# A change to a kernel

A Trainium2 kernel in raw Bass. Each change is traced through the code before it is run; then its result is given, and at the end why.

## The inputs

From the reference program:

~~~python
kernel_name = 'mk_adaln_d1_jaxref_r4_3e8f2e'
~~~

The reference program's inputs, by name, type and shape:

~~~text
L0_attn_x: float32 [4, 512, 512]
L0_attn_Wxproj: float32 [257, 512]
L0_attn_Winproj: float32 [128, 512]
L0_attn_Woutproj: float32 [512, 128]
L0_attn_conv_w: float32 [512, 1, 4]
L0_attn_conv_b: float32 [512]
L0_attn_A_log: float32 [128]
L0_attn_D: float32 [512]
L0_ffn_w_router: float32 [2, 512]
L0_ffn_w_fc: float32 [2, 2048, 512]
L0_ffn_w_proj: float32 [2, 512, 2048]
L0_c: float32 [4, 512]
L0_wmod: float32 [512, 3072]
~~~

## The kernel

This version passes the check below. Parts that the changes do not touch are left out, as marked.

~~~python
import concourse.bass as bass
from concourse import mybir
import numpy as np
from contextlib import ExitStack
F32 = mybir.dt.float32
F32R = mybir.dt.float32r
I32 = mybir.dt.int32
U32 = mybir.dt.uint32
ALU = mybir.AluOpType
ACT = mybir.ActivationFunctionType
P = 128
NB = 4
L = 512
DM = 512
S = 128
TAPS = 4
PAD = TAPS - 1
HID = 2048
NE = 2
TOK = NB * L
KT = DM // P
TJ = L // P
TILE = 256
SUB = TILE // P
NT = TOK // TILE + 1
ROWS = NT * TILE
HB = 256
NHB = HID // HB
HM = HB // P
CH = 8
ROW = DM + 8
XRING = 3
FIRST = 2
RING = 4
MODW = 3 * DM + 8
EPS = 1e-5
NO_TOKEN = 2 * TOK - 1
class Steps:
    def __init__(self, eng, sem):
        self.eng, self.sem, self.n = eng, sem, 0
    def mark(self, ins):
        ins.then_inc(self.sem, 1)
        self.n += 1
        return self.n
    def settle(self):
        self.eng.wait_ge(self.sem, self.n)
    def link(self, ins):
        self.mark(ins)
        self.settle()
def wait(eng, sem, count):
    if isinstance(count, int) and count <= 0:
        return
    eng.wait_ge(sem, count)
def build(nc, x, cT, wmod, wx, win, wout, conv_w, conv_b, A_log, Dvec, w_router, wffn, out):
    with ExitStack() as ctx:
        base = (nc.sbuf_base + 63) // 64 * 64
        def at(name, shape, dt, offset):
            return nc.alloc_sbuf_tensor_at(name, shape, dt, offset=base + offset)
        def sem(name):
            return ctx.enter_context(nc.semaphore(name))
        def psum(name):
            return ctx.enter_context(nc.psum_tensor(name, [P, 512], F32))
        CHB = CH * 512 * 4
# ... lines 64 to 66 left out
        XSB = KT * ROWS * 4
        o_acc = o_xs + 2 * XSB
        AB = HM * TILE * 4
# ... lines 70 to 84 left out
        gb_row = [[at(f"gb_row{o}_{s}", [P, DM], F32, o_wlo + (SUB * o + s) * DM * 4) for s in range(SUB)] for o in range(RING)]
        res = at("res", [P, 2, TJ, ROW], F32, o_whi + CHB)
        z = at("z", [P, TJ, DM], F32, o_wlo + CHB)
        h2 = at("h2", [P, TJ, DM], F32, o_wlo + CHB + TJ * DM * 4)
        cur = [o_xs]
        def take(name, shape, dt=F32):
            o = cur[0]
            cur[0] += (int(np.prod(shape[1:])) * 4 + 31) // 32 * 32
            assert cur[0] <= o_const, cur[0] - o_const
            return at(name, shape, dt, o)
# ... lines 95 to 124 left out
        def const(name, shape, dt=F32):
            o = cur[0]
            cur[0] += (int(np.prod(shape[1:])) * 4 + 31) // 32 * 32
            assert cur[0] <= top, cur[0] - top
            return at(name, shape, dt, o)
        ident = const("ident", [P, P])
        before = const("before", [P, P])
        ones = const("ones", [P, P])
        wdiff = const("wdiff", [P, DM])
        gap = const("gap", [P, ROW])
        c_sb = const("c_sb", [P, KT * NB])
        sc = const("sc", [P, KT * NB])
        sct = const("sct", [P, KT * NB])
        cw = const("cw", [P, KT, TAPS])
        cb = const("cb", [P, KT])
        Dv = const("Dv", [P, KT])
        Al = const("Al", [P, 1])
        Acol = const("Acol", [P, 1])
        cols = const("cols", [P, 3, KT, NB])
        Dga = const("Dga", [P, KT, NB])
        st = const("st", [P, TJ, 6])
        mv = const("mv", [P, TJ, 2])
        ve = const("ve", [P, TJ])
        nmean = const("nmean", [P, TJ])
        sumsq = const("sumsq", [P, TJ])
        eps_col = const("eps_col", [P, 1])
        r0 = const("r0", [P, TJ])
        lnv = const("lnv", [P, TJ])
        tt = const("tt", [P, TJ])
        rs = const("rs", [P, TJ])
        nm = const("nm", [P, TJ])
        st2 = const("st2", [P, TJ, 6])
        mv2 = const("mv2", [P, TJ, 2])
        ve2 = const("ve2", [P, TJ])
        r02 = const("r02", [P, TJ])
        lnv2 = const("lnv2", [P, TJ])
        tt2 = const("tt2", [P, TJ])
        rs2 = const("rs2", [P, TJ])
        nm2 = const("nm2", [P, TJ])
        lg = const("lg", [P, TJ])
        m1 = const("m1", [P, TJ])
        al = const("al", [P, TJ])
        eal = const("eal", [P, TJ])
        den = const("den", [P, TJ])
        incl = const("incl", [P, TJ])
        rank = const("rank", [P, TJ])
        pos = const("pos", [P, TJ])
        run = const("run", [P, 1])
        posI = const("posI", [P, TJ], I32)
        tokbat = const("tokbat", [P, NB * TJ, 2], I32)
        tokF = const("tokF", [P, NB * TJ])
        back = const("back", [P, NB * TJ])
        n0f = const("n0f", [P, 1])
        n0I = const("n0I", [P, 1], I32)
        firstf = const("firstf", [P, 1])
        firstI = const("firstI", [P, 1], I32)
        gapf = const("gapf", [P, SUB])
        gapI = const("gapI", [P, SUB], I32)
        bank = [psum(f"bank{i}") for i in range(8)]
        pT = bank[0:2]
        pB, pC, pD, pX = bank[2:6]
        pR = bank[6:8]
        hP = bank[0:2]
        yP = bank[2:4]
        xP = bank[4:6]
        ga_dram = nc.dram_tensor("ga_rows", [NB, DM], F32, kind="Internal").ap()
        gb_dram = nc.dram_tensor("gb_rows", [NB, DM], F32, kind="Internal").ap()
        mod_dram = nc.dram_tensor("mod_rows", [NB, MODW], F32, kind="Internal").ap()
        rows_dram = nc.dram_tensor("sorted_tokens", [ROWS, DM], F32, kind="Internal").ap()
        res_dram = nc.dram_tensor("sorted_residuals", [ROWS, ROW], F32, kind="Internal").ap()
        s_c = sem("c_landed")
        s_wm = [sem(f"wmod_landed{i}") for i in range(6)]
        s_small = sem("small_landed")
        s_wt = sem("mixer_weights_landed")
        s_wr = sem("router_landed")
        s_gbc = sem("ga_broadcast_landed")
        s_bc = [sem(f"mod_broadcast_landed{b}") for b in range(NB)]
        s_md = sem("mod_stored")
        s_x = [sem(f"x_landed{b}") for b in range(NB)]
        s_raw = [sem("raw_fc_landed"), sem("raw_proj_landed")]
        s_xs = [sem(f"sorted_landed{i}") for i in range(NT)]
        s_rr = [[sem(f"res_row_landed{o}_{i}") for i in range(SUB)] for o in range(RING)]
        s_sc1 = sem("tokens_scattered")
        s_sc2 = sem("residuals_scattered")
        s_gr = [[sem(f"gb_row_landed{o}_{i}") for i in range(SUB)] for o in range(RING)]
        s_out = [[sem(f"out_scattered{o}_{i}") for i in range(SUB)] for o in range(RING)]
        s_pass = sem("waits_passed")
        s_const = sem("pool_consts")
        s_dconst = sem("dve_consts")
        s_sil = sem("silu_exp_done")
        s_silu = sem("silu_ready")
        s_mc = sem("mod_columns_done")
        s_cols = sem("mod_columns_ready")
        s_mm = sem("mod_row_done")
        s_mr = sem("mod_row_ready")
        s_g5 = sem("gb_row_copied")
        s_wdb = sem("delta_weights_ready")
        s_Dga = sem("D_ga_ready")
        s_diag = sem("diagonals_ready")
        s_wd = sem("router_difference_ready")
        s_wg = sem("out_weights_ready")
        s_A = sem("A_exp_done")
        s_An = sem("A_ready")
        s_zz = sem("mixer_stats_ready")
        s_nmean = sem("negative_mean_ready")
        s_sumsq = sem("square_sum_ready")
        s_l0 = sem("mixer_ln_step")
        s_r0 = sem("mixer_rstd_guess")
        s_rs = sem("mixer_rstd_ready")
        s_z = sem("z_ready")
        s_zT = sem("zT_done")
        s_hT = sem("hT_ready")
        s_y0 = sem("last_tap_ready")
        s_cv = sem("conv_done")
        s_pd = sem("delta_product_done")
        s_pb = sem("B_C_products_done")
        s_px = sem("state_product_done")
        s_ab = sem("abs_ready")
        s_u = sem("exp_minus_abs_ready")
        s_w1 = sem("one_plus_u_ready")
        s_lw = sem("log_ready")
        s_dl = sem("delta_ready")
        s_dA = sem("decay_ready")
        s_bu = sem("Bu_ready")
        s_hm = sem("state_ready")
        s_y = sem("mixer_output_done")
        s_x2 = sem("x2_ready")
        s_ve2 = sem("expert_stats_ready")
        s_l2 = sem("expert_ln_step")
        s_r2 = sem("expert_rstd_guess")
# ... lines 255 to 266 left out
        s_rk = sem("ranks_ready")
        s_pos = sem("positions_ready")
        s_tid = sem("token_numbers_ready")
        s_n0 = sem("count_ready")
# ... lines 271 to 288 left out
        EARLY = {1: (0, 1, 2), 2: (3, 4, 5), 3: (6, 7)}
        DVE_H2 = (2, 3)
        def h2_by_pool(b):
            return [j for j in range(TJ) if not (b == NB - 1 and j in DVE_H2)]
        def z2_by_act(b):
            return [j for j in range(TJ) if not (b == NB - 1 and j in DVE_H2)]
        def next_rows(t):
            return (t + 1,) if t == FIRST else (t + 1,) if FIRST < t < NT - 1 else ()
        def split_after(t):
            return range(FIRST) if t == FIRST else (t - 1,) if t > FIRST else ()
        def out_bank(b, j):
            return (pD, pT[0], pT[1], pX)[j] if b == NB - 1 else (pD, pR[0], pR[1], pX)[j]
        block = ctx.enter_context(nc.Block())
        @block.sync
        def _(sp):
            def load_wmod(n, row):
                sp.dma_start(wm[n][:, :, :], wmod[row]).then_inc(s_wm[n], 16)
            def load_x(b):
                wait(sp, s_x2, TJ * (b - XRING + 1))
                sp.dma_start(x_in[:, b % XRING], x[b]).then_inc(s_x[b], 16)
            def load_rows(tiles):
                for t in tiles:
                    sp.dma_start(sorted_rows[:, SUB * t:SUB * t + SUB],
                                 rows_dram[TILE * t:TILE * t + TILE].rearrange("(s p) d -> p s d", p=P)).then_inc(s_xs[t], 16)
            sp.dma_start(c_sb[:, :], cT).then_inc(s_c, 16)
            load_wmod(0, 1)
            load_x(0)
            load_wmod(1, 0)
            for dst, src in ((cw[:, :, :], conv_w), (cb[:, :], conv_b), (Dv[:, :], Dvec), (Al[:, :], A_log)):
                sp.dma_start(dst, src).then_inc(s_small, 16)
            load_wmod(2, 2)
            for dst, src in ((wx_sb[:, :, :], wx), (win_sb[:, :, :], win), (wout_sb[:, :], wout)):
                sp.dma_start(dst, src).then_inc(s_wt, 16)
            load_x(1)
            load_wmod(3, 4)
            sp.dma_start(wr[:, :, :].rearrange("p e d -> p (e d)"),
                         w_router.rearrange("e d -> (e d)").partition_broadcast(P)).then_inc(s_wr, 16)
            load_x(2)
            load_wmod(4, 3)
            load_wmod(5, 5)
            sp.wait_ge(s_mr, 3)
            sp.dma_start(ga_dram, modrow[:, 2, :]).then_inc(s_md, 16)
            sp.wait_ge(s_md, 16)
            for b in range(NB):
                sp.dma_start(ga_bc[:, b, :], ga_dram[b].partition_broadcast(P)).then_inc(s_gbc, 16)
            load_x(3)
            sp.wait_ge(s_mr, 5)
            sp.dma_start(mod_dram, packed[:, :]).then_inc(s_md, 16)
            sp.wait_ge(s_md, 32)
            for b in range(NB):
                sp.dma_start(bc[:, b, :], mod_dram[b].partition_broadcast(P)).then_inc(s_bc[b], 16)
            sp.wait_ge(s_mr, 6)
            sp.dma_start(gb_dram, modrow[:, 3, :]).then_inc(s_md, 16)
            sp.wait_ge(s_md, 48)
            for i in range(2):
                sp.dma_start(raw[:, 4 * i:4 * i + 4], wffn[0][:, 4 * i:4 * i + 4]).then_inc(s_raw[i], 16)
            sp.wait_ge(s_x2, TJ * NB)
            sp.wait_ge(s_first, 1)
            early_rows = sp.value_load(firstI[0:1, 0:1], min_val=0, max_val=(NB - 1) * L)
            with sp.If(early_rows > FIRST * TILE - 1):
                sp.wait_ge(s_sc1, 16 * (NB - 1) * TJ)
            with sp.Else():
                sp.wait_ge(s_sc1, 16 * (NB * TJ + SUB))
            load_rows(range(FIRST))
            for i in range(2):
                sp.wait_ge(s_whi, 4 * i + 4)
                sp.wait_ge(s_wlo, 4 * i + 4)
                sp.dma_start(raw[:, 4 * i:4 * i + 4], wffn[1, :, 4 * i:4 * i + 4]).then_inc(s_raw[i], 16)
            sp.wait_ge(s_sc1, 16 * (NB * TJ + SUB))
            load_rows(range(FIRST, NT))
            with sp.Fori(2, NHB) as hb:
                for i in range(2):
                    sp.wait_ge(s_whi, CH * (hb - 1) + 4 * i + 4)
                    sp.wait_ge(s_wlo, CH * (hb - 1) + 4 * i + 4)
                    sp.dma_start(raw[:, 4 * i:4 * i + 4], wffn[hb, :, 4 * i:4 * i + 4]).then_inc(s_raw[i], 16)
            sp.wait_ge(s_whi, CH * NHB)
            sp.wait_ge(s_wlo, CH * NHB)
            sp.wait_ge(s_sc2, 16 * (NB * TJ + SUB))
            sp.wait_ge(s_yy[SUB - 1], NT * (NHB - 1))
            for t in range(NT):
                for s in range(SUB):
                    wait(sp, s_out[t % RING][s], 16 * (t // RING))
                    sp.dma_start(res_row[t % RING][s][:, :], res_dram[TILE * t + P * s:TILE * t + P * s + P, :]).then_inc(s_rr[t % RING][s], 16)
        @block.gpsimd
        def _(pool):
            pool.memset(ident[:, :], 0.0).then_inc(s_const, 1)
            pool.memset(before[:, :], 1.0).then_inc(s_const, 1)
            pool.iota(tokbat[:, :, 0], pattern=[[P, NB * TJ]], base=0, channel_multiplier=1).then_inc(s_const, 1)
            pool.iota(tokbat[:, :, 1], pattern=[[1, NB], [0, TJ]], base=0, channel_multiplier=0).then_inc(s_const, 1)
            pool.memset(gap[:, :], 0.0).then_inc(s_const, 1)
            pool.wait_ge(s_const, 5)
            pool.affine_select(out=ident[:, :], in_=ident[:, :], compare_op=ALU.not_equal, fill=1.0, base=0,
                               pattern=[[-1, P]], channel_multiplier=1).then_inc(s_const, 1)
            pool.affine_select(out=before[:, :], in_=before[:, :], compare_op=ALU.is_gt, fill=0.0, base=0,
                               pattern=[[1, P]], channel_multiplier=-1).then_inc(s_const, 1)
            pool.iota(gap[:, DM + 1:DM + 2].bitcast(I32), pattern=[[0, 1]], base=NO_TOKEN,
                      channel_multiplier=0).then_inc(s_const, 1)
            pool.wait_ge(s_const, 8)
            pool.wait_ge(s_wt, 48)
            pool.wait_ge(s_gbc, 16 * NB)
            for b in range(NB):
                pool.tensor_tensor(woutg[:, b, :], wout_sb[:, :], ga_bc[:, b, :], ALU.mult).then_inc(s_wg, 1)
            pool.memset(res[:, :, :, DM:ROW], 0.0).then_inc(s_pad, 1)
            pool.wait_ge(s_pad, 1)
            def low(hb, c):
                pool.wait_ge(s_whi, CH * hb + c + 1)
                pool.tensor_tensor(Wlo[:, hb % 2, c, :], raw[:, c, :], Whi[:, hb % 2, c, :].bitcast(F32),
                                   ALU.subtract).then_inc(s_wlo, 1)
            for b in range(NB):
                wait(pool, s_sc2, 16 * TJ * (b - 1))
                pool.tensor_copy(res[:, b % 2, :, DM + 1:DM + 3].bitcast(I32), tokbat[:, TJ * b:TJ * b + TJ, :]).then_inc(s_tid, 1)
                for c in EARLY.get(b, ()):
                    low(0, c)
                pool.wait_ge(s_bc[b], 16)
                for n, j in enumerate(h2_by_pool(b)):
                    pool.wait_ge(s_lg, TJ * b + j + 1)
                    pool.tensor_tensor(h2[:, j, :], h2[:, j, :], bc[:, b, 0:DM], ALU.mult).then_inc(s_h2m, 1)
                    pool.wait_ge(s_h2m, TJ * b + n + 1)
                    pool.tensor_tensor(h2[:, j, :], h2[:, j, :], bc[:, b, DM:2 * DM], ALU.add).then_inc(s_h2, 1)
                pool.wait_ge(s_pos, b + 1)
                pool.wait_ge(s_h2, TJ * b + len(h2_by_pool(b)))
                for j in range(TJ):
                    if b == NB - 1 and j in DVE_H2:
                        pool.wait_ge(s_h2d, DVE_H2.index(j) + 1)
                    pool.indirect_dma_start(out=rows_dram, out_offset=bass.IndirectOffsetOnAxis(ap=posI[:, j:j + 1], axis=0),
                                            in_=h2[:, j, :], in_offset=None).then_inc(s_sc1, 16)
                if b == NB - 1:
                    pool.wait_ge(s_n0, 2)
                    for g in range(SUB):
                        pool.indirect_dma_start(out=rows_dram, out_offset=bass.IndirectOffsetOnAxis(ap=gapI[:, g:g + 1], axis=0),
                                                in_=gap[:, 0:DM], in_offset=None).then_inc(s_sc1, 16)
                pool.wait_ge(s_tw, b + 1)
                pool.wait_ge(s_tid, b + 1)
                for j in range(TJ):
                    pool.indirect_dma_start(out=res_dram, out_offset=bass.IndirectOffsetOnAxis(ap=posI[:, j:j + 1], axis=0),
                                            in_=res[:, b % 2, j, :], in_offset=None).then_inc(s_sc2, 16)
            for g in range(SUB):
                pool.indirect_dma_start(out=res_dram, out_offset=bass.IndirectOffsetOnAxis(ap=gapI[:, g:g + 1], axis=0),
                                        in_=gap[:, :], in_offset=None).then_inc(s_sc2, 16)
            pool.wait_ge(s_sc1, 16 * (NB * TJ + SUB))
            with pool.Fori(1, NHB) as hb:
                with pool.Fori(0, CH) as c:
                    low(hb, c)
            def gather_gb(t):
                for s in range(SUB):
                    pool.wait_ge(s_rr[t % RING][s], 16 * (t // RING + 1))
                    wait(pool, s_or[s], t - RING + 1)
                    pool.indirect_dma_start(out=gb_row[t % RING][s][:, :], out_offset=None, in_=gb_dram,
                                            in_offset=bass.IndirectOffsetOnAxis(
                                                ap=res_row[t % RING][s][:, DM + 2:DM + 3].bitcast(I32), axis=0)).then_inc(s_gr[t % RING][s], 16)
            pool.wait_ge(s_yy[SUB - 1], NT * (NHB - 1))
            for t in range(RING - 1):
                gather_gb(t)
            for t in range(NT):
                for s in range(SUB):
                    pool.wait_ge(s_or[s], t + 1)
                    pool.indirect_dma_start(out=out, out_offset=bass.IndirectOffsetOnAxis(
                                                ap=res_row[t % RING][s][:, DM + 1:DM + 2].bitcast(I32), axis=0),
                                            in_=acc[:, SUB * t + s, :], in_offset=None, bounds_check=TOK - 1,
                                            oob_is_err=False).then_inc(s_out[t % RING][s], 16)
                if t + RING - 1 < NT:
                    gather_gb(t + RING - 1)
            for t in range(NT - RING, NT):
                for s in range(SUB):
                    pool.wait_ge(s_out[t % RING][s], 16 * (t // RING + 1))
        @block.scalar
        def _(act):
            def stats1(b):
                act.wait_ge(s_x[b], 16)
                wait(act, s_rs, b)
                act.wait_ge(s_zT, KT * b)
                for j in range(TJ):
                    act.activation(z[:, j, :], x_in[:, b % XRING, j, :], ACT.Identity, scale=-1.0 / DM,
                                   accum_out=nmean[:, j:j + 1]).then_inc(s_nmean, 1)
                for j in range(TJ):
                    act.wait_ge(s_nmean, TJ * (b - 2) + j + 1)
                    act.activation(z[:, j, :], x_in[:, b % XRING, j, :], ACT.Square, bias=nmean[:, j:j + 1],
                                   accum_out=sumsq[:, j:j + 1]).then_inc(s_sumsq, 1)
            def guess1(b):
                if b < 2:
                    act.wait_ge(s_zz, b + 1)
                    act.activation(lnv[:, :], ve[:, :], ACT.Ln).then_inc(s_l0, 1)
                else:
                    act.wait_ge(s_sumsq, TJ * (b - 1))
                    act.activation(lnv[:, :], sumsq[:, :], ACT.Ln, bias=eps_col[:, 0:1], scale=1.0 / DM).then_inc(s_l0, 1)
                act.wait_ge(s_l0, b + 1)
                act.activation(r0[:, :], lnv[:, :], ACT.Exp, scale=-0.5).then_inc(s_r0, 1)
            def normalize1(b):
                act.wait_ge(s_rs, b + 1)
                wait(act, s_zT, KT * b)
                for j in range(TJ):
                    act.activation(z[:, j, :], x_in[:, b % XRING, j, :], ACT.Identity, bias=nm[:, j:j + 1],
                                   scale=rs[:, j:j + 1]).then_inc(s_z, 1)
# ... lines 482 to 495 left out
            def exp_minus_abs(b):
                act.wait_ge(s_pd, b + 1)
                wait(act, s_dl, b)
                act.activation(u[:, :], pD[:, :], ACT.Abs).then_inc(s_ab, 1)
                act.wait_ge(s_ab, b + 1)
                act.activation(u[:, :], u[:, :], ACT.Exp, scale=-1.0).then_inc(s_u, 1)
            def log_part(b):
                act.wait_ge(s_w1, b + 1)
                act.activation(lw[:, :], w1[:, :], ACT.Ln).then_inc(s_lw, 1)
            def decay(b):
                act.wait_ge(s_dl, b + 1)
                wait(act, s_hm, b)
                act.activation(dA[:, :], delta[:, :], ACT.Exp, scale=Acol[:, 0:1]).then_inc(s_dA, 1)
            def guess2(b):
                act.wait_ge(s_ve2, b + 1)
                act.activation(lnv2[:, :], ve2[:, :], ACT.Ln).then_inc(s_l2, 1)
                act.wait_ge(s_l2, b + 1)
                act.activation(r02[:, :], lnv2[:, :], ACT.Exp, scale=-0.5).then_inc(s_r2, 1)
            def normalize2(b):
                act.wait_ge(s_rs2, b + 1)
                wait(act, s_sc1, 16 * TJ * b)
                for j in z2_by_act(b):
                    act.activation(h2[:, j, :], res[:, b % 2, j, 0:DM], ACT.Identity, bias=nm2[:, j:j + 1],
                                   scale=rs2[:, j:j + 1]).then_inc(s_z2, 1)
            def margin_exp(b):
                act.wait_ge(s_al, b + 1)
                act.activation(eal[:, :], al[:, :], ACT.Exp, scale=-1.0).then_inc(s_ea, 1)
            def diagonals(b):
                for k in range(KT):
                    act.activation(diag[:, b, k, :], ident[:, :], ACT.Identity, scale=Dga[:, k, b:b + 1]).then_inc(s_diag, 1)
            def split(hb, c):
                act.activation(Whi[:, hb % 2, c, :], raw[:, c, :], ACT.Copy).then_inc(s_whi, 1)
# ... lines 528 to 551 left out
                if b + 1 < NB:
                    diagonals(b + 1)
                for c in EARLY.get(b, ()):
                    act.wait_ge(s_raw[c // 4], 16)
                    split(0, c)
                if b + 1 < NB:
                    exp_minus_abs(b + 1)
                    log_part(b + 1)
                if b + 2 < NB:
                    normalize1(b + 2)
                if b + 1 < NB:
                    decay(b + 1)
                guess2(b)
                if b == 0:
                    act.wait_ge(s_wg, NB)
                normalize2(b)
                if b + 2 < NB:
                    modulate1(b + 2)
                else:
                    margin_exp(b)
            def high_rows(t):
                for s in range(SUB * t, SUB * t + SUB):
                    act.wait_ge(s_xt, s + 1)
                    act.activation(XShi[:, :, P * s:P * s + P], xP[s % 2][:, :].rearrange("p (k t) -> p k t", k=KT),
                                   ACT.Copy).then_inc(s_xhi, 1)
            def job(hb, t, between=()):
                i = NT * hb + t
                for m in range(HM):
                    act.wait_ge(s_h[m], i + 1)
                    wait(act, s_q[m], i)
                    act.activation(relu_h[:, m, :], hP[m][:, 0:TILE], ACT.Relu).then_inc(s_relu[m], 1)
                for n in between:
                    high_rows(n)
                for m in range(HM):
                    act.wait_ge(s_q[m], i + 1)
                    wait(act, s_au[m], i)
                    act.activation(ahi[:, m, :], twice_h[:, m, :], ACT.Square, scale=0.5).then_inc(s_ah[m], 1)
                    wait(act, s_al2[m], i)
                    act.activation(a_full[:, m, :], twice_h[:, m, :], ACT.Square, scale=0.5).then_inc(s_af[m], 1)
            for t in range(FIRST):
                high_rows(t)
            for t in range(NT):
                for n in next_rows(t):
                    high_rows(n)
                job(0, t, (FIRST,) if t == FIRST - 1 else ())
                if t == FIRST:
                    act.wait_ge(s_sc2, 16 * (NB * TJ + SUB))
                for c in split_after(t):
                    act.wait_ge(s_raw[c // 4], 32)
                    split(1, c)
            with act.Fori(1, NHB - 1) as hb:
                job(hb, 0)
                act.wait_ge(s_yy[SUB - 1], NT * hb)
                for i in range(2):
                    with act.Fori(4 * i, 4 * i + 4) as c:
                        job(hb, c + 1)
                        act.wait_ge(s_raw[i], 16 * (hb + 2))
                        split(hb + 1, c)
            with act.Fori(0, NT) as t:
                job(NHB - 1, t)
        @block.tensor
        def _(pe):
            def mod_row(r):
                wait(pe, s_mr, r - 1)
                if r >= 4:
                    pe.wait_ge(s_x2, r - 1)
                pe.wait_ge(s_wm[r], 16)
                for k in range(KT):
                    mm = pe.matmul(pR[r % 2][0:NB, :], sc[:, NB * k:NB * k + NB], wm[r][:, k, :],
                                   start=(k == 0), stop=(k == KT - 1))
                mm.then_inc(s_mm, 1)
            def mod_columns(rows):
                for n in rows:
                    for k in range(KT):
                        o = NB * (KT * n + k)
                        mm = pe.transpose(pX[:, o:o + NB], modrow[0:NB, n, P * k:P * k + P], ident[0:NB, 0:NB])
                mm.then_inc(s_mc, 1)
            def transposes1(b, ks=range(KT)):
                for k in ks:
                    wait(pe, s_hT, KT * b + k - 1)
                    for j in range(TJ):
                        if k == 0:
                            pe.wait_ge(s_z, TJ * b + j + 1)
                        mm = pe.transpose(pT[k % 2][:, P * j:P * j + P], z[:, j, P * k:P * k + P], ident[:, :])
                    mm.then_inc(s_zT, 1)
            def delta_product(b):
                wait(pe, s_dl, b)
                for k in range(KT):
                    pe.wait_ge(s_hT, KT * b + k + 1)
                    mm = pe.matmul(pD[:, :], wdb[:, k, :], hT[:, k, PAD:PAD + L], start=(k == 0), stop=(k == KT - 1))
                mm.then_inc(s_pd, 1)
            def B_C_products(b):
                wait(pe, s_hm, b)
                for n, bk in enumerate((pB, pC)):
                    for k in range(KT):
                        mm = pe.matmul(bk[:, :], wx_sb[:, k, S * n:S * n + S], hT[:, k, PAD:PAD + L],
                                       start=(k == 0), stop=(k == KT - 1))
                    mm.then_inc(s_pb, 1)
            def state_product(b):
                for k in range(KT):
                    pe.wait_ge(s_cv, KT * b + k + 1)
                    mm = pe.matmul(pX[:, :], win_sb[:, k, :], xc[:, b % 2, k, :], start=(k == 0), stop=(k == KT - 1))
                mm.then_inc(s_px, 1)
# ... lines 655 to 671 left out
            def state_output(b, j):
                pe.matmul(out_bank(b, j)[:, :], hs[:, P * j:P * j + P], woutg[:, b, :], start=False, stop=True).then_inc(s_y, 1)
            def early_skips(b):
                return (0, 1, 2) if b == NB - 1 else (0,)
            def mixer_output(b):
                for j in (3, 1, 2):
                    if j not in early_skips(b):
                        skip_product(b, j)
                pe.wait_ge(s_hm, b + 1)
                pe.wait_ge(s_wg, b + 1)
                for j in range(TJ):
                    state_output(b, j)
            def prefix(b):
                if b == 0:
                    pe.wait_ge(s_g5, 1)
                pe.wait_ge(s_m1, b + 1)
                pe.wait_ge(s_x2, TJ * (b + 1))
                pe.matmul(pR[0][:, 0:TJ], before[:, :], m1[:, :], start=True, stop=True).then_inc(s_pf, 1)
                pe.matmul(pR[1][:, 0:TJ], ones[:, :], m1[:, :], start=True, stop=True).then_inc(s_pf, 1)
# ... lines 691 to 728 left out
            def transpose_rows(t):
                for s in range(SUB * t, SUB * t + SUB):
                    pe.wait_ge(s_xs[t], 16)
                    wait(pe, s_xhi, s - 1)
                    wait(pe, s_xlo, s - 1)
                    for k in range(KT):
                        mm = pe.transpose(xP[s % 2][:, P * k:P * k + P], sorted_rows[:, s, P * k:P * k + P], ident[:, :])
                    mm.then_inc(s_xt, 1)
            PARTS = ((0, 0), (0, 1), (1, 0))
            W, XS, A = (Whi, Wlo), (XShi, XSlo), (ahi, alo)
            def fc(par, hb, t):
                i = NT * hb + t
                def body(e):
                    for m in range(HM):
                        n = 0
                        for k in range(KT):
                            for wp, xp in PARTS:
                                o = HB * (k % 2) + P * m
                                mm = pe.matmul(hP[m][:, 0:TILE], W[wp][:, par, 2 * e + k // 2, o:o + P],
                                               XS[xp][:, k, bass.ds(t * TILE, TILE)],
                                               start=(n == 0), stop=(n == 3 * KT - 1))
                                n += 1
                        mm.then_inc(s_h[m], 1)
# ... lines 752 to 757 left out
            def proj(par, hb, t):
                i = NT * hb + t
                def body(e, subs):
                    for m in range(HM):
                        for s in range(SUB):
                            if s not in subs:
# ... lines 764 to 766 left out
                                continue
                            for n, (ap, wp) in enumerate(PARTS):
                                mm = pe.matmul(yP[s][:, :], A[ap][:, m, P * s:P * s + P], W[wp][:, par, 4 + 2 * e + m, :],
                                               start=(m == 0 and n == 0), stop=(m == HM - 1 and n == 2))
                            if m == HM - 1:
# ... lines 772 to 788 left out
            def fc_weights_ready(hb):
                pe.wait_ge(s_whi, CH * hb + CH // 2)
                pe.wait_ge(s_wlo, CH * hb + CH // 2)
            def proj_weights_ready(hb):
                pe.wait_ge(s_whi, CH * (hb + 1))
                pe.wait_ge(s_wlo, CH * (hb + 1))
            def rest_of_block(par, hb, last=False):
                fc(par, hb, 1)
                proj_weights_ready(hb)
                proj(par, hb, 0)
                with pe.Fori(2, NT) as t:
                    fc(par, hb, t)
                    proj(par, hb, t - 1)
                if not last:
                    fc_weights_ready(hb + 1)
                    fc(1 - par, hb + 1, 0)
                proj(par, hb, NT - 1)
# ... lines 806 to 832 left out
        def _(dve):
            own = Steps(dve, s_dve)
            z2_done = {}
            def stats(rows, stt, mvt, vet, done):
                if rows is not None:
                    for j in range(TJ):
                        own.mark(dve.bn_stats(stt[:, j, :], rows(j)))
                own.settle()
                dve.sem_inc(s_pass, 1)
                for j in range(TJ):
                    own.mark(dve.bn_aggr(mvt[:, j, :], stt[:, j, :]))
                own.settle()
                dve.tensor_scalar(vet[:, :], mvt[:, :, 1], EPS, None, ALU.add).then_inc(done, 1)
            def newton1_steps(b):
                def first():
                    dve.wait_ge(s_r0, b + 1)
                    wait(dve, s_z, TJ * b)
                    own.mark(dve.tensor_tensor(tt[:, :], r0[:, :], r0[:, :], ALU.mult))
                    dve.wait_ge(s_sumsq, TJ * (b - 1))
                    own.link(dve.tensor_scalar(ve[:, :], sumsq[:, :], 1.0 / DM, EPS, ALU.mult, ALU.add))
                def second():
                    own.mark(dve.tensor_tensor(tt[:, :], tt[:, :], ve[:, :], ALU.mult))
                def third():
                    own.settle()
                    own.mark(dve.tensor_scalar(tt[:, :], tt[:, :], -0.5, 1.5, ALU.mult, ALU.add))
                def fourth():
                    own.settle()
                    own.link(dve.tensor_tensor(rs[:, :], r0[:, :], tt[:, :], ALU.mult))
                    dve.tensor_tensor(nm[:, :], nmean[:, :], rs[:, :], ALU.mult).then_inc(s_rs, 1)
                return first, second, third, fourth
            def newton(vet, guess, tmp, rst, mvt, nmt, ready):
                own.link(dve.tensor_tensor(tmp[:, :], guess[:, :], guess[:, :], ALU.mult))
                own.link(dve.tensor_tensor(tmp[:, :], tmp[:, :], vet[:, :], ALU.mult))
                own.link(dve.tensor_scalar(tmp[:, :], tmp[:, :], -0.5, 1.5, ALU.mult, ALU.add))
                own.link(dve.tensor_tensor(rst[:, :], guess[:, :], tmp[:, :], ALU.mult))
                dve.scalar_tensor_tensor(nmt[:, :], mvt[:, :, 0], -1.0, rst[:, :], ALU.mult, ALU.mult).then_inc(ready, 1)
            def stats1(b):
                dve.wait_ge(s_x[b], 16)
                wait(dve, s_rs, b)
                stats(lambda j: x_in[:, b % XRING, j, :], st, mv, ve, s_zz)
            def newton1(b):
                dve.wait_ge(s_r0, b + 1)
                dve.wait_ge(s_zz, b + 1)
                wait(dve, s_z, TJ * b)
                newton(ve, r0, tt, rs, mv, nm, s_rs)
            def conv(b, tap, ks, done):
                for k in ks:
                    if tap == 0:
                        dve.wait_ge(s_y0, KT * b + k + 1)
                    else:
                        dve.wait_ge(s_dve, done[k])
                    ins = dve.scalar_tensor_tensor(xc[:, b % 2, k, :], hT[:, k, tap:tap + L],
                                                   cw[:, k, tap:tap + 1], xc[:, b % 2, k, :], ALU.mult, ALU.add)
                    if tap < PAD - 1:
                        done[k] = own.mark(ins)
                    else:
                        ins.then_inc(s_cv, 1)
            def softplus_residue(b):
                dve.wait_ge(s_u, b + 1)
                wait(dve, s_lw, b)
                dve.tensor_scalar(w1[:, :], u[:, :], 1.0, None, ALU.add).then_inc(s_w1, 1)
                dve.wait_ge(s_w1, b + 1)
                own.link(dve.scalar_tensor_tensor(u[:, :], w1[:, :], -1.0, u[:, :], ALU.add, ALU.subtract))
            def softplus(b):
                dve.wait_ge(s_lw, b + 1)
                own.link(dve.tensor_tensor(lw[:, :], lw[:, :], u[:, :], ALU.subtract))
                wait(dve, s_dA, b)
                dve.scalar_tensor_tensor(delta[:, :], pD[:, :], 0.0, lw[:, :], ALU.max, ALU.add).then_inc(s_dl, 1)
# ... lines 901 to 924 left out
            def residual(b, j):
                dve.wait_ge(s_y, TJ * b + j + 1)
                dve.tensor_tensor(res[:, b % 2, j, 0:DM], out_bank(b, j)[:, :], x_in[:, b % XRING, j, :], ALU.add).then_inc(s_x2, 1)
            def stats2(b):
                dve.wait_ge(s_x2, TJ * (b + 1))
                wait(dve, s_rs2, b)
                rows = lambda j: res[:, b % 2, j, 0:DM]
                if b == NB - 1:
                    own.mark(dve.bn_stats(st2[:, TJ - 1, :], rows(TJ - 1)))
                    rows = None
                stats(rows, st2, mv2, ve2, s_ve2)
            def newton2(b):
                dve.wait_ge(s_r2, b + 1)
                dve.wait_ge(s_ve2, b + 1)
                wait(dve, s_z2, TJ * b)
                newton(ve2, r02, tt2, rs2, mv2, nm2, s_rs2)
            def margins(b):
                dve.wait_ge(s_bc[b], 16)
                for j in range(TJ):
                    if j in z2_by_act(b):
                        dve.wait_ge(s_z2, TJ * b + j + 1)
                    else:
                        dve.wait_ge(s_dve, z2_done[j])
                    dve.tensor_tensor_reduce(junk[:, :], h2[:, j, :], bc[:, b, 2 * DM:3 * DM], 1.0, 0.0, ALU.mult, ALU.add,
                                             lg[:, j:j + 1]).then_inc(s_lg, 1)
                    dve.wait_ge(s_lg, TJ * b + j + 1)
                own.link(dve.tensor_scalar(lg[:, :], lg[:, :], bc[:, b, 3 * DM:3 * DM + 1], None, ALU.add))
                dve.tensor_scalar(m1[:, :], lg[:, :], 0.0, None, ALU.is_gt).then_inc(s_m1, 1)
                dve.scalar_tensor_tensor(al[:, :], lg[:, :], -1.0, lg[:, :], ALU.mult, ALU.max).then_inc(s_al, 1)
            def row_candidates(b):
                dve.wait_ge(s_m1, b + 1)
                own.link(dve.tensor_tensor(pos[:, :], m1[:, :], back[:, TJ * b:TJ * b + TJ], ALU.mult))
                own.mark(dve.tensor_tensor(pos[:, :], pos[:, :], tokF[:, TJ * b:TJ * b + TJ], ALU.add))
            def counts(b):
                dve.wait_ge(s_pf, 2 * b + 2)
                own.mark(dve.tensor_tensor_scan(incl[:, :], ones[:, 0:TJ], pR[1][:, 0:TJ], run[:, 0:1], ALU.mult, ALU.add))
            def ranks(b):
                own.settle()
                own.mark(dve.tensor_copy(run[:, :], incl[:, TJ - 1:TJ]))
                own.link(dve.tensor_tensor(rank[:, :], incl[:, :], pR[1][:, 0:TJ], ALU.subtract))
                dve.tensor_tensor(rank[:, :], rank[:, :], pR[0][:, 0:TJ], ALU.add).then_inc(s_rk, 1)
                if b == NB - 2:
                    own.link(dve.tensor_scalar(firstf[:, :], run[:, :], -1.0, float((NB - 1) * L), ALU.mult, ALU.add))
                    dve.tensor_copy(firstI[:, :], firstf[:, :]).then_inc(s_first, 1)
            def positions(b):
                dve.wait_ge(s_rk, b + 1)
                wait(dve, s_sc1, 16 * TJ * b)
                wait(dve, s_sc2, 16 * TJ * b)
                dve.tensor_tensor(posI[:, :], pos[:, :], rank[:, :], ALU.subtract).then_inc(s_pos, 1)
            def top_weight(b):
                dve.wait_ge(s_ea, b + 1)
                own.link(dve.tensor_scalar(den[:, :], eal[:, :], 1.0, None, ALU.add))
                dve.wait_ge(s_pad, 1)
                dve.reciprocal(res[:, b % 2, :, DM:DM + 1], den[:, :].rearrange("p (j o) -> p j o", o=1)).then_inc(s_tw, 1)
            def clamp(g, sg, ab, signal):
                own.link(dve.tensor_scalar(sg, g, 0.0, 2.0, ALU.is_ge, ALU.mult))
                own.link(dve.scalar_tensor_tensor(ab, g, -1.0, g, ALU.mult, ALU.max))
                own.link(dve.tensor_scalar(ab, ab, 0.25, None, ALU.max))
                dve.scalar_tensor_tensor(g, sg, -1.0, ab, ALU.add, ALU.mult).then_inc(signal, 1)
            def mod_row(r, dst, one):
                dve.wait_ge(s_mm, r + 1)
                return dve.tensor_scalar(dst, pR[r % 2][0:NB, :], one, None, ALU.add)
            def clamp_row(n):
                clamp(modrow[0:NB, n, :], junk[0:NB, :], modrow[0:NB, 0, :], s_mr)
            def columns(lo, hi, n):
                dve.wait_ge(s_mc, n)
                return dve.tensor_copy(cols[:, lo:hi, :, :].rearrange("p n k b -> p (n k b)"),
                                       pX[:, KT * NB * lo:KT * NB * hi])
            own.mark(dve.memset(ones[:, :], 1.0))
            own.mark(dve.memset(run[:, :], 0.0))
            dve.memset(hT[:, :, 0:PAD], 0.0).then_inc(s_dconst, 1)
            dve.wait_ge(s_sil, 1)
            own.link(dve.tensor_scalar(sct[:, :], sc[:, :], 1.0, None, ALU.add))
            own.link(dve.reciprocal(sct[:, :], sct[:, :]))
            dve.tensor_tensor(sc[:, :], c_sb[:, :], sct[:, :], ALU.mult).then_inc(s_silu, 1)
            dve.memset(packed[:, 3 * DM:MODW], 0.0).then_inc(s_dconst, 1)
            dve.memset(eps_col[:, :], EPS).then_inc(s_dconst, 1)
            stats1(0)
            newton1(0)
            mod_row(0, modrow[0:NB, 1, :], 1.0).then_inc(s_mr, 1)
            mod_row(1, modrow[0:NB, 0, :], 0.0).then_inc(s_mr, 1)
            dve.wait_ge(s_wt, 48)
            for k in range(KT):
                ins = dve.tensor_scalar(wdb[:, k, :], ones[:, :], wx_sb[:, k, 2 * S:2 * S + 1], None, ALU.mult)
                if k < KT - 1:
                    own.mark(ins)
                else:
                    ins.then_inc(s_wdb, 1)
            columns(0, 2, 1).then_inc(s_cols, 1)
            own.link(mod_row(2, modrow[0:NB, 2, :], 0.0))
            clamp_row(2)
            dve.wait_ge(s_A, 1)
            dve.tensor_scalar(Acol[:, :], Acol[:, :], -1.0, None, ALU.mult).then_inc(s_An, 1)
            taps = {}
            conv(0, 0, range(KT), taps)
            softplus_residue(0)
            conv(0, 1, range(KT), taps)
            softplus(0)
            conv(0, 2, range(KT), taps)
            stats1(1)
            columns(2, 3, 2).then_inc(s_cols, 1)
            dve.wait_ge(s_cols, 2)
            for k in range(KT):
                dve.tensor_scalar(Dga[:, k, :], cols[:, 2, k, :], Dv[:, k:k + 1], None, ALU.mult).then_inc(s_Dga, 1)
            newton1(1)
            dve.wait_ge(s_wr, 16)
            own.link(dve.tensor_tensor(wdiff[:, :], wr[:, 1, :], wr[:, 0, :], ALU.subtract))
            dve.wait_ge(s_dconst, 3)
            for b in range(NB):
                nxt = b + 1 < NB
                scan(b)
                if b == 0:
                    own.link(mod_row(3, packed[0:NB, 0:DM], 1.0))
                    dve.tensor_tensor(packed[0:NB, 2 * DM:3 * DM], packed[0:NB, 0:DM], wdiff[0:NB, :], ALU.mult).then_inc(s_mr, 1)
                wait(dve, s_sc2, 16 * TJ * (b - 1))
                taps = {}
                newton_steps = newton1_steps(b + 2) if b + 2 < NB else None
                between = [lambda: conv(b + 1, 0, (0, 1), taps), lambda: conv(b + 1, 0, (2, 3), taps),
                           lambda: conv(b + 1, 1, (0, 1), taps), lambda: conv(b + 1, 1, (2, 3), taps)]
                for j in range(TJ):
                    if nxt:
                        between[j]()
                    residual(b, j)
                    if b + 2 < NB and j == 3:
                        newton_steps[0]()
                    if b == NB - 1 and j < TJ - 1:
                        dve.wait_ge(s_x2, TJ * b + j + 1)
                        own.mark(dve.bn_stats(st2[:, j, :], res[:, b % 2, j, 0:DM]))
                if nxt:
                    for k in range(KT):
                        if k == 2:
                            softplus_residue(b + 1)
                        conv(b + 1, 2, (k,), taps)
                        if newton_steps and k < 3:
                            newton_steps[k + 1]()
                    softplus(b + 1)
                if b == 0:
                    own.link(mod_row(4, packed[0:NB, DM:2 * DM], 0.0))
                    dve.tensor_tensor_reduce(junk[0:NB, :], packed[0:NB, DM:2 * DM], wdiff[0:NB, :], 1.0, 0.0, ALU.mult,
                                             ALU.add, packed[0:NB, 3 * DM:3 * DM + 1]).then_inc(s_mr, 1)
                    dve.wait_ge(s_mr, 5)
                stats2(b)
                newton2(b)
                if b == 0:
                    mod_row(5, modrow[0:NB, 3, :], 0.0).then_inc(s_g5, 1)
                    own.link(dve.tensor_copy(tokF[:, :], tokbat[:, :, 0]))
                    own.link(dve.tensor_scalar(back[:, :], tokF[:, :], -1.0, float(ROWS - 1), ALU.mult, ALU.add))
                if b == NB - 1:
                    dve.wait_ge(s_rs2, b + 1)
                    dve.wait_ge(s_sc1, 16 * TJ * b)
                    for j in DVE_H2:
                        z2_done[j] = own.mark(dve.tensor_scalar(h2[:, j, :], res[:, b % 2, j, 0:DM], rs2[:, j:j + 1],
                                                                nm2[:, j:j + 1], ALU.mult, ALU.add))
                margins(b)
                if b == NB - 1:
                    row_candidates(b)
                    counts(b)
                    ranks(b)
                    positions(b)
                    own.link(dve.tensor_scalar(n0f[:, :], run[:, :], -1.0, float(TOK), ALU.mult, ALU.add))
                    dve.tensor_copy(n0I[:, :], n0f[:, :]).then_inc(s_n0, 1)
                    own.link(dve.tensor_scalar(gapf[:, :], tokF[:, 0:SUB], n0f[:, 0:1], None, ALU.add))
                    dve.tensor_copy(gapI[:, :], gapf[:, :]).then_inc(s_n0, 1)
                    for j in DVE_H2:
# ... lines 1089 to 1095 left out
            def low_rows(t):
                for s in range(SUB * t, SUB * t + SUB):
                    dve.wait_ge(s_xhi, s + 1)
                    dve.tensor_tensor(XSlo[:, :, P * s:P * s + P], xP[s % 2][:, :].rearrange("p (k t) -> p k t", k=KT),
                                      XShi[:, :, P * s:P * s + P].bitcast(F32), ALU.subtract).then_inc(s_xlo, 1)
            def twice(hb, t):
                i = NT * hb + t
                for m in range(HM):
                    dve.wait_ge(s_relu[m], i + 1)
                    wait(dve, s_af[m], i)
                    dve.tensor_tensor(twice_h[:, m, :], relu_h[:, m, :], hP[m][:, 0:TILE], ALU.add).then_inc(s_q[m], 1)
            def low(hb, t):
                i = NT * hb + t
                for m in range(HM):
                    dve.wait_ge(s_af[m], i + 1)
                    wait(dve, s_au[m], i)
                    dve.tensor_tensor(alo[:, m, :], a_full[:, m, :], ahi[:, m, :].bitcast(F32),
                                      ALU.subtract).then_inc(s_al2[m], 1)
            def accumulate(mode, hb, t):
                i = NT * hb + t
                for s in range(SUB):
                    dve.wait_ge(s_yy[s], i + 1)
                    sub = acc[:, bass.ds(SUB * t + s, 1), :].rearrange("p o d -> p (o d)")
                    if mode == "first":
                        dve.tensor_copy(sub, yP[s][:, :]).then_inc(s_yu[s], 1)
                    else:
                        dve.tensor_tensor(sub, sub, yP[s][:, :], ALU.add).then_inc(s_yu[s], 1)
# ... lines 1123 to 1134 left out
            def finish_block(mode, hb):
                twice(hb, 0)
                accumulate(mode, hb - 1, NT - 1)
                low(hb, 0)
# ... lines 1139 to 1165 left out
def kernel(**inputs):
# ... lines 1167 to 1169 left out
    def rows(m):
        return m.reshape(m.shape[0] // P, P, -1).transpose(1, 0, 2)
    fc = a["ffn_w_fc"].reshape(NE, NHB, HB, KT, P).transpose(1, 4, 0, 3, 2).reshape(NHB, P, CH // 2, 512)
    proj = a["ffn_w_proj"].reshape(NE, DM, NHB, HM, P).transpose(2, 4, 0, 3, 1).reshape(NHB, P, CH // 2, 512)
    arrays = {
# ... lines 1175 to 1184 left out
        "w_router": a["ffn_w_router"],
        "wffn": np.concatenate([fc, proj], axis=2),
    }
    arrays = {k: np.ascontiguousarray(v) for k, v in arrays.items()}
    nc = bacc.Bacc("TRN2", target_bir_lowering=False, num_devices=1)
    args = [nc.dram_tensor(k, v.shape, mybir.dt.from_np(v.dtype), kind="ExternalInput").ap() for k, v in arrays.items()]
    out = nc.dram_tensor("out", (TOK, DM), F32, kind="ExternalOutput").ap()
# ... lines 1192 to 1195 left out
~~~

## The check

Each version is built for the chip and then run in the instruction-level simulator with its race detector on. The run must end, and the outputs must be finite and agree with the reference within bounds. A version can fail by a data race, a semaphore race, a deadlock, NaN or inf, wrong values, a read of memory that it has not written, or a refusal by the build. The simulator fills memory that was never written with NaN and refuses most reads of bytes that still belong to an earlier tile.

## Change 1, to the kernel above

~~~diff
--- before.py
+++ after.py
@@ -170,7 +170,7 @@
         rank = const("rank", [P, TJ])
         pos = const("pos", [P, TJ])
         run = const("run", [P, 1])
-        posI = const("posI", [P, TJ], I32)
+        posI = const("posI", [P, 2, TJ], I32)
         tokbat = const("tokbat", [P, NB * TJ, 2], I32)
         tokF = const("tokF", [P, NB * TJ])
         back = const("back", [P, NB * TJ])
@@ -350,12 +350,14 @@
             with sp.Else():
                 sp.wait_ge(s_sc1, 16 * (NB * TJ + SUB))
             load_rows(range(FIRST))
-            for i in range(2):
+            def second_block(i):
                 sp.wait_ge(s_whi, 4 * i + 4)
                 sp.wait_ge(s_wlo, 4 * i + 4)
                 sp.dma_start(raw[:, 4 * i:4 * i + 4], wffn[1, :, 4 * i:4 * i + 4]).then_inc(s_raw[i], 16)
+            second_block(0)
             sp.wait_ge(s_sc1, 16 * (NB * TJ + SUB))
             load_rows(range(FIRST, NT))
+            second_block(1)
             with sp.Fori(2, NHB) as hb:
                 for i in range(2):
                     sp.wait_ge(s_whi, CH * (hb - 1) + 4 * i + 4)
@@ -410,7 +412,7 @@
                 for j in range(TJ):
                     if b == NB - 1 and j in DVE_H2:
                         pool.wait_ge(s_h2d, DVE_H2.index(j) + 1)
-                    pool.indirect_dma_start(out=rows_dram, out_offset=bass.IndirectOffsetOnAxis(ap=posI[:, j:j + 1], axis=0),
+                    pool.indirect_dma_start(out=rows_dram, out_offset=bass.IndirectOffsetOnAxis(ap=posI[:, b % 2, j:j + 1], axis=0),
                                             in_=h2[:, j, :], in_offset=None).then_inc(s_sc1, 16)
                 if b == NB - 1:
                     pool.wait_ge(s_n0, 2)
@@ -420,7 +422,7 @@
                 pool.wait_ge(s_tw, b + 1)
                 pool.wait_ge(s_tid, b + 1)
                 for j in range(TJ):
-                    pool.indirect_dma_start(out=res_dram, out_offset=bass.IndirectOffsetOnAxis(ap=posI[:, j:j + 1], axis=0),
+                    pool.indirect_dma_start(out=res_dram, out_offset=bass.IndirectOffsetOnAxis(ap=posI[:, b % 2, j:j + 1], axis=0),
                                             in_=res[:, b % 2, j, :], in_offset=None).then_inc(s_sc2, 16)
             for g in range(SUB):
                 pool.indirect_dma_start(out=res_dram, out_offset=bass.IndirectOffsetOnAxis(ap=gapI[:, g:g + 1], axis=0),
@@ -968,9 +970,9 @@
                     dve.tensor_copy(firstI[:, :], firstf[:, :]).then_inc(s_first, 1)
             def positions(b):
                 dve.wait_ge(s_rk, b + 1)
-                wait(dve, s_sc1, 16 * TJ * b)
-                wait(dve, s_sc2, 16 * TJ * b)
-                dve.tensor_tensor(posI[:, :], pos[:, :], rank[:, :], ALU.subtract).then_inc(s_pos, 1)
+                wait(dve, s_sc1, 16 * TJ * (b - 1))
+                wait(dve, s_sc2, 16 * TJ * (b - 1))
+                dve.tensor_tensor(posI[:, b % 2, :], pos[:, :], rank[:, :], ALU.subtract).then_inc(s_pos, 1)
             def top_weight(b):
                 dve.wait_ge(s_ea, b + 1)
                 own.link(dve.tensor_scalar(den[:, :], eal[:, :], 1.0, None, ALU.add))
~~~

### Trace

1. The diff, hunk by hunk.
 - `posI` grows from [P, 4] to [P, 2, 4] int32.
 - On `sp`, the reload of `raw` for block 1 becomes `second_block(0)`, then the full `s_sc1` wait, `load_rows(range(2, NT))`, then `second_block(1)`.
 - The token scatter into `rows_dram` takes its offsets from `posI[:, b % 2, j:j + 1]`, counting on `s_sc1`.
 - The residual scatter into `res_dram` takes the same slice, counting on `s_sc2`.
 - `positions(b)` waits for 64*(b-1) on `s_sc1` and `s_sc2` in place of 64*b, and writes `posI[:, b % 2, :]`.

2. Space and shape. `const` rounds bytes up to 32. The old `posI` has 4*4 = 16 bytes, taken as 32. The new one has 2*4*4 = 32 bytes, taken as 32. No later tensor moves. The offset operand is still [P, 1] int32, and the VectorE output is [P, 4] int32, the same shape as `pos` and `rank`. Each half is written by `positions(b)` before `s_pos` reaches b+1, and Pool waits for `s_pos, b + 1` before both scatters. The operand is legal and written first.

3. The `sp` hunk: can the later `second_block(1)` close a cycle? The full wait is 16*(16+2) = 288 on `s_sc1`. Those scatters depend on Pool's batch loop, which needs `low(0, c)` for c up to 7, hence `s_whi` up to 8 from the early splits. These splits read `raw` at `s_raw` = 16, supplied by the first loads. None of them needs block 1. ScalarE first needs the second half at `split_after(5)`, c = 4, with `s_raw[1]` at 32. Before that it needs rows of tiles 2 onward, which `sp` now loads earlier than `second_block(1)`. No edge runs back from `s_sc1` to that reload.

4. Overwrite of `raw` by the same hunk. `second_block(0)` waits for `s_whi` 4 and `s_wlo` 4, `second_block(1)` for 8 and 8. Chunks 4 to 7 have been read by both `split(0, c)` and `low(0, c)` by then. The `Fori(2, NHB)` follows with thresholds 12 and 16. Each `s_raw[i]` gets its second 16 from one DMA, whose first 16 was already consumed before its wait could pass. The hunk is closed.

5. `s_sc1`, now waited at 64*(b-1) in `positions(b)`. Could batch b-1's token scatters be counted in place of batch b-2's? `normalize2(b)` has `wait(act, s_sc1, 16 * TJ * b)`, and batch b's scatters follow `s_h2`, which follows `s_lg` and the normalised rows. So batch 1 issues only after the count is 64, batch 2 after 128. In batch 3 the VectorE rows also follow `dve.wait_ge(s_sc1, 16 * TJ * b)` = 192. At 64*(b-1) exactly batches 0 to b-2 have landed. This semaphore keeps one batch in flight at a time.

6. `s_sc2` needs the same question, since it has no such wait in `normalize2`. Before the change:
 - `positions(1)` waited for 64, so batch 0's four residual scatters had landed before `s_pos` became 2, and so before Pool issued batch 1's.
 - `positions(2)` waited for 128, `positions(3)` for 192.
 Each batch of increments was therefore ordered after the previous one.

7. After the change, b = 0: `positions(0)` waits for nothing. Pool issues four token scatters, waits for `s_tw` 1 and `s_tid` 1, and issues four residual scatters, R0, worth 64 on `s_sc2`. No wait follows R0 directly.

8. b = 1: Pool's `wait(pool, s_sc2, 16 * TJ * (b - 1))` has count 0 and emits nothing. The VectorE wait of loop 1 also has count 0. `positions(1)` now asks for 0. `normalize2(1)` asks for 64 on `s_sc1` only, which says nothing of R0. Pool then passes `s_pos` 2, `s_tw` 2 and `s_tid` 2 and issues R1. On the printed lines nothing makes R1 wait for R0.

9. Does the shared Pool queue order them? The Trainium skill's DMA page says completion through one queue is not ordered, and that two DMAs in flight on one semaphore let later engine completions fill an earlier count. Each DMA adds its 16 as separate engines finish. Issue order does not close this.

10. b = 2: Pool's top-of-loop wait is `s_sc2` >= 64, and it stands after the issue of R1 in Pool's own program. Up to 128 increments can be pending, from R0 and R1. The value 64 can be R0 whole, or part of R0 and part of R1. The wait then lets `tokbat` be copied into `res[:, 0]`, which an R0 scatter may still be reading. `positions(2)` has the same threshold and overwrites `posI[:, 0, :]`, which R0 uses for its offsets. The VectorE wait of loop 2 guards `residual(2, j)` on `res[:, 0]` with 64 as well.

11. b = 3: thresholds 128 against R0, R1 and R2, of which R1 and R2 can overlap in the same way. The final waits, 16*(16+2) = 288, are totals and are exact.

12. The body of `scan`, part of the ScalarE body and lines 1089 to 1095 are left out, so the calls of `positions` and `top_weight` for early batches are unseen. An unseen wait on `s_sc2` could order R1 after R0. The printed loop has no call of either function between its `s_sc2` wait and the residuals, and no printed line orders R1 after R0.

13. Weighing. The `sp` reorder, the operand shapes and `s_sc1` hold. The fault is on `s_sc2`: removing the count of 64 from `positions(1)` puts two batches in flight on one semaphore, and Pool's wait for 64 at b = 2 can be met by different increments. Overwrites of `res` under outstanding reads are the consequence, behind that same ambiguous wait. The forecast is a semaphore race at the partial-count wait, with a data race as the second candidate.

Verdict before the run: it fails with a semaphore race (chance of passing: 14 in 100).

### Result

The version failed with a semaphore race.

~~~text
SemaphoreRace: Pool (I-407) increments semaphore 140:residuals_scattered from 64 to 80 and is not ordered after DVE (I-4573)'s wait for it >= 64, which can be met by Pool (I-355) (incremented it to 16), Pool (I-358) (incremented it to 32), Pool (I-361) (incremented it to 48), Pool (I-364) (incremented it to 64) and also by Pool (I-358) (incremented it to 32), Pool (I-361) (incremented it to 48), Pool (I-364) (incremented it to 64) and this update: on hardware the wait may pass after either.
~~~

## Trying a fix

Steps 8 and 10 found it: I-355 to I-364 are R0's four increments, I-407 R1's first, and I-4573 a VectorE wait for 64. Pool must wait for 64*b on `s_sc2` before issuing R_b; restoring `positions`'s count would also undo the double-buffered `posI`.

~~~diff
--- before.py
+++ after.py
@@ -422,4 +422,5 @@
                 pool.wait_ge(s_tw, b + 1)
                 pool.wait_ge(s_tid, b + 1)
+                wait(pool, s_sc2, 16 * TJ * b)
                 for j in range(TJ):
                     pool.indirect_dma_start(out=res_dram, out_offset=bass.IndirectOffsetOnAxis(ap=posI[:, b % 2, j:j + 1], axis=0),
~~~

Each residual batch is issued only after all earlier ones landed, so increments from R1, R2 and R3 follow those counted by waits for 64, 128 and 192. No cycle arises: R_(b-1) is issued earlier in Pool's program. `positions` keeps its shorter wait and both `posI` halves. The `s_sc1` chain and the `sp` reorder looked sound, so the remaining risk is a hidden second fault involving left-out lines. Chance of passing: 90 in 100.

The patched version passed the check.

The run confirms that one Pool wait before each residual batch after the first removes the reported race; it was not run on a chip. It cures the fault, giving up any overlap between consecutive residual batches; on the printed lines, token scatters can still overlap the previous residuals. "Pool must wait" is too strong: a VectorE wait for the same count before `s_tw` is raised would also hold back R_b. The `sp` hunk passed only with the rest, so it is not proven alone.

## Why change 1 failed

The deciding rule, in the message and in the Trainium skill's DMA page: DMAs in flight on one semaphore can fill each other's count. Among DMA increments, one that a wait does not count is safe only if ordered after that wait or after the increments it counts. Before the change, `positions(b)` gave the second order through `s_pos`. A chip could let `residual` overwrite `res[:, 0]` under an unfinished scatter (not run).

The trace in hindsight. The forecast was right. Steps 6 to 10 decided it. Step 13 singles out Pool's wait at b = 2, which is ambiguous on the printed lines too; the message names a DVE wait, a kind that step 10 had also named. Step 12 left open whether an unseen line orders batch 1 after batch 0; the message settles that none does. The data race named second was not reported; the patched version removes its cause, since a count of 64*(b-1) again means that batches 0 to b-2 have landed before `res` and `posI` are reused.

To carry over. When a change relaxes a DMA count wait to let two batches overlap, check whether that wait also kept them apart on one shared semaphore, and recheck every partial-count wait on it.
